# A change to a kernel

A Trainium2 kernel in raw Bass. Each change is traced through the code before it is run; then its result is given, and at the end why.

## The inputs

From the reference program:

~~~python
kernel_name = 'mk_vit_tower_postln_d2_tok_img768_r4_0d3096'
~~~

The reference program's inputs, by name, type and shape:

~~~text
x: float32 [64, 96, 96, 3]
L0_tok_W_proj: float32 [768, 192]
L0_tok_b_proj: float32 [192]
L0_tok_pos_table: float32 [36, 192]
L0_attn_W_Q: float32 [12, 192, 64]
L0_attn_b_Q: float32 [12, 64]
L0_attn_W_K: float32 [12, 192, 64]
L0_attn_b_K: float32 [12, 64]
L0_attn_W_V: float32 [12, 192, 64]
L0_attn_b_V: float32 [12, 64]
L0_attn_W_O: float32 [12, 64, 192]
L0_attn_b_O: float32 [192]
L0_ffn_gumbel_weights: float32 [3]
L0_ffn_n1l_g: float32 [192]
L0_ffn_n1l_b: float32 [192]
L0_ffn_n1s_g: float32 [192]
L0_ffn_n1s_b: float32 [192]
L0_ffn_w_qkv: float32 [192, 576]
L0_ffn_w_proj: float32 [192, 192]
L0_ffn_b_proj: float32 [192]
L0_ffn_n2l_g: float32 [192]
L0_ffn_n2l_b: float32 [192]
L0_ffn_n2s_g: float32 [192]
L0_ffn_n2s_b: float32 [192]
L0_ffn_w_fc1: float32 [192, 768]
L0_ffn_b_fc1: float32 [768]
L0_ffn_w_fc2: float32 [768, 192]
L0_ffn_b_fc2: float32 [192]
L1_attn_w_qkv: float32 [576, 192]
L1_attn_b_qkv: float32 [576]
L1_attn_w_proj: float32 [192, 192]
L1_attn_b_proj: float32 [192]
L1_ffn_router_w: float32 [192, 8]
L1_ffn_w_gate: float32 [8, 192, 192]
L1_ffn_w_up: float32 [8, 192, 192]
L1_ffn_w_down: float32 [8, 192, 192]
L1_ffn_ws_gate: float32 [192, 768]
L1_ffn_ws_up: float32 [192, 768]
L1_ffn_ws_down: float32 [768, 192]
L1_ffn_sg_w: float32 [192, 1]
L1_ffn_sg_b: float32 [1]
~~~

## The kernel

This version passes the check below. Parts that the changes do not touch are left out, as marked.

~~~python
from contextlib import ExitStack
import numpy as np
import concourse.bass as bass
import concourse.mybir as mybir
F32 = mybir.dt.float32
F32R = mybir.dt.float32r
U32 = mybir.dt.uint32
ALU = mybir.AluOpType
ACT = mybir.ActivationFunctionType
AX = mybir.AxisListType
P = 128
IMAGES, SIDE, PATCH = 64, 96, 16
SEQ = (SIDE // PATCH) ** 2
TOK = IMAGES * SEQ
D = 192
DB = D - P
PATCH_K = PATCH * PATCH * 3
HEADS = 12
# ... lines 19 to 23 left out
UNIT = 2 * SEQ
# ... lines 25 to 27 left out
WIDE = UNITS * UNIT
HB = HEADS // 2
MT = 128
# ... lines 31 to 34 left out
NT = TOK // P
RING = 9
QP = 64 + SEQ
# ... lines 38 to 65 left out
        last = nc.tensor.matmul(out, weights[:, cols], toks[:, :], start=(group == 0 and n == 0),
                                stop=(group == 2 and n == 2), skip_group_check=True)
# ... lines 68 to 109 left out
        emit(sp, [stage[0] for stage in stages])
# ... lines 111 to 125 left out
class FirstTokens:
    def __init__(self, nc, psum, ident, neg_half, rows_, x, banks, ready, norm=None, room=None):
        self.nc, self.ident, self.neg_half, self.rows, self.ready, self.norm = nc, ident, neg_half, rows_, ready, norm
# ... lines 129 to 139 left out
        self.mean_var = part(at + 18, 6).rearrange("p (t n) -> p t n", t=3)
        self.var, self.rstd = part(at + 24, 3), part(at + 27, 3)
    ROOM = 3 * D + 2 * MW + 30
    def statistics(self, dve, S):
# ... lines 144 to 148 left out
        for t in range(3):
            wait_apart(dve, S["next_stats_ready"], t + 1)
            self.nc.vector.bn_aggr(self.mean_var[:, t, :], self.stats[:, t, :]).then_inc(S["next_mean_ready"], 1)
# ... lines 152 to 179 left out
    def scale(self, act, S):
        pass
    def round(self, act, S):
# ... lines 183 to 191 left out
        nc.scalar.activation(self.a_hi, self.x_a, ACT.Copy).then_inc(S["next_rounded"], 1)
        nc.scalar.activation(self.b[0:DB, :], self.x_b, ACT.Copy).then_inc(S["next_rounded"], 1)
# ... lines 194 to 198 left out
class FirstGroupedTokens(FirstTokens):
    ROOM = 3 * D + 2 * MW + 30
    def __init__(self, nc, psum, ident, neg_half, rows_, x, banks, ready, norm, room):
        self.nc, self.ident, self.neg_half, self.rows, self.ready, self.norm = nc, ident, neg_half, rows_, ready, norm
# ... lines 203 to 208 left out
        self.mean_var = room[:, at + 18:at + 24].rearrange("p (t n) -> p t n", t=3)
        self.var, self.rstd = room[:, at + 24:at + 27], room[:, at + 27:at + 30]
# ... lines 211 to 217 left out
    def scale(self, act, S):
# ... lines 219 to 221 left out
        nc.scalar.activation(self.x_a, self.turned_a, ACT.Identity, bias=ba, scale=ga).then_inc(S["next_affine"], 1)
        nc.scalar.activation(self.x_b, self.turned_b, ACT.Identity, bias=bb, scale=gb).then_inc(S["next_affine"], 1)
    def round(self, act, S):
        nc, x = self.nc, self.x
        act.wait_ge(S["next_affine"], 2)
        nc.scalar.activation(x.first[0:DB, :], self.x_a[0:DB], ACT.Copy).then_inc(S["next_rounded"], 1)
        nc.scalar.activation(x.mid[DB:TILE, :], self.x_a[DB:TILE], ACT.Copy).then_inc(S["next_rounded"], 1)
        nc.scalar.activation(x.last_hi[:, :], self.x_b, ACT.Copy).then_inc(S["next_rounded"], 1)
        nc.scalar.activation(x.mid[0:32, :], self.x_a[DB:TILE], ACT.Copy).then_inc(S["next_rounded"], 1)
# ... lines 231 to 237 left out
def keep_going(nc, out, ident, constants, times):
    for _ in range(times):
        nc.tensor.matmul(out[:, 0:2 * D], ident[:, :], constants, start=True, stop=True)
def wide_stage(nc, kept, small, psum, ident, neg_half, name, rings, make_following, h_tok, w_q, w_k, w_v, w_o, bias, q_bias, k_bias, out_bias):
    groups, units = TOK // WIDE, TOK // UNIT
    per_group, chunks = units // groups, 6
    steps = units + 3
# ... lines 245 to 249 left out
    def ready_tiles(k):
        done = [min(units, max(0, j - 2)) * UNIT // P for j in (k - 1, k)]
        return list(range(done[0], done[1]))
# ... lines 253 to 261 left out
    with Sems(nc, name, kept) as S, ExitStack() as ctx:
        def sb(nm, shape, dt=F32):
            return ctx.enter_context(nc.sbuf_tensor(f"{name}_{nm}", shape, dt))
# ... lines 265 to 274 left out
        prob_t = [sb(f"prob_t{p}", [UNIT, HEADS, UNIT]) for p in range(2)]
        z_t = sb("z_t", [P, chunks, z_ring])
        stats, mean_var = sb("stats", [P, NT, 6]), sb("mean_var", [P, NT, 2])
        var_eps, rstd = sb("var_eps", [P, NT]), sb("rstd", [P, NT])
        def bank(b):
            return psum[:, b * BANK:(b + 1) * BANK]
# ... lines 281 to 288 left out
        def turned_ps(p):
# ... lines 290 to 297 left out
        last = per_group * (groups - 1)
# ... lines 299 to 310 left out
        def _(pool):
            def out_pow(t):
                pool.wait_ge(S["var_ready"], t + 1)
                nc.gpsimd.tensor_tensor(rstd[:, t:t + 1], var_eps[:, t:t + 1], neg_half[:, 0:1], ALU.pow
                                        ).then_inc(S["rstd_ready"], 1)
# ... lines 316 to 357 left out
        def _(pe):
# ... lines 359 to 459 left out
            for k in range(steps):
# ... lines 461 to 479 left out
                if k == units + 1:
                    pe.wait_ge(S["scores_taken"], units)
# ... lines 482 to 494 left out
        def _(act):
            def round_x(g):
# ... lines 497 to 499 left out
                nc.scalar.activation(a_hi[:, at], bank(0)[:, 0:n], ACT.Copy).then_inc(S["x_rounded"], 1)
                nc.scalar.activation(b_x[0:DB, at], bank(1)[0:DB, 0:n], ACT.Copy).then_inc(S["x_rounded"], 1)
            def copy_q(g, c):
                act.wait_ge(S["q_done"], chunks * g + c + 1)
                if g >= 2:
                    act.wait_ge(S["scores_done"], per_group * (g - 1))
                nc.scalar.activation(q[g % 2][:, c, 0:WIDE], q_bank(c), ACT.Identity,
                                     bias=q_bias[:, c:c + 1], scale=1 / 8).then_inc(S["q_copied"], 1)
            def copy_k_low(g, n):
                act.wait_ge(S["k_done"], chunks * g + n + 1)
                if g >= 2:
                    act.wait_ge(S["scores_done"], per_group * (g - 1))
                else:
                    act.wait_ge(S["keys_cleared"], g + 1)
                nc.scalar.activation(k_diag[g % 2][0:DB, n, 0, :], k_bank(n)[0:DB, :], ACT.Identity,
                                     bias=k_bias[0:DB, n:n + 1]).then_inc(S["k_low_copied"], 1)
# ... lines 516 to 573 left out
        def _(dve):
            def split_x(g):
# ... lines 576 to 578 left out
                nc.vector.tensor_tensor(a_lo[:, at], bank(0)[:, 0:n], a_hi[:, at].bitcast(F32), ALU.subtract)
                nc.vector.tensor_tensor(b_x[DB:P, at], bank(1)[0:DB, 0:n], b_x[0:DB, at].bitcast(F32), ALU.subtract
                                        ).then_inc(S["x_split"], 1)
            def copy_k_high(g, n):
                dve.wait_ge(S["k_done"], chunks * g + n + 1)
                if g >= 2:
                    dve.wait_ge(S["scores_done"], per_group * (g - 1))
# ... lines 586 to 589 left out
            def take_scores(k):
# ... lines 591 to 594 left out
                nc.vector.tensor_tensor(pr, scores_ps[0:QP], mask, ALU.add).then_inc(S["scores_taken"], 1)
# ... lines 596 to 599 left out
            def sum_up(k):
# ... lines 601 to 610 left out
                nc.vector.reciprocal(recip[k % 2][64:QP, :, 1], row_sum[64:QP, :]).then_inc(S["recip_ready"], 1)
            def add_residual(t):
# ... lines 613 to 619 left out
                nc.vector.bn_aggr(mean_var[:, t, :], stats[:, t, :]).then_inc(S["mean_ready"], 1)
                dve.wait_ge(S["mean_ready"], t + 1)
                nc.vector.tensor_scalar(var_eps[:, t:t + 1], mean_var[:, t, 1:2], EPS, None, ALU.add
                                        ).then_inc(S["var_ready"], 1)
            def post_norm(t):
                dve.wait_ge(S["rstd_ready"], t + 1)
                nc.vector.tensor_scalar(h_tok[:, t, :], h_tok[:, t, :], mean_var[:, t, 0:1], rstd[:, t:t + 1],
                                        ALU.subtract, ALU.mult).then_inc(S["y_ready"], 1)
# ... lines 628 to 630 left out
            for k in range(steps):
                g, j = k // per_group + 1, k % per_group
                if j == 0 and g < groups:
                    split_x(g)
                if 1 <= k <= units:
                    sum_up(k - 1)
                if k < units:
# ... lines 638 to 641 left out
                for t in ready_tiles(k - 1):
                    post_norm(t)
                for t in ready_tiles(k):
# ... lines 645 to 652 left out
            for t in ready_tiles(steps - 1):
                post_norm(t)
def narrow_stage(nc, S, ctx, psum, ident, neg_half, name, rings, following, h_tok, y_tok, w, out_ws, head_mask, qk_bias, k_bias_by_head,
                 bias_hk, norms, postnorm, side=None):
    groups, units = TOK // WIDE, TOK // UNIT
    per_group = units // groups
    steps = units + 3
# ... lines 660 to 665 left out
    def ready_tiles(k):
        done = [min(units, max(0, j - 2)) * UNIT // P for j in (k - 1, k)]
        return list(range(done[0], done[1]))
    last, first_tiles = per_group * (groups - 1), tiles_upto(0)
    def sb(nm, shape, dt=F32):
        return ctx.enter_context(nc.sbuf_tensor(f"{name}_{nm}", shape, dt))
# ... lines 672 to 678 left out
    prob = [sb(f"prob{p}", [QP, HEADS, SEQ]) for p in range(3)]
    row_max = [sb(f"row_max{p}", [QP, HEADS]) for p in range(2)]
    row_sum = sb("row_sum", [QP, HEADS])
    recip = [sb(f"recip{p}", [QP, HEADS]) for p in range(2)]
    prob_t = [sb(f"prob_t{p}", [3 * SEQ, 4, 2, SEQ]) for p in range(2)]
# ... lines 684 to 689 stand in the diff
        pre_stats, pre_mv = sb("pre_stats", [P, NT, 6]), sb("pre_mv", [P, NT, 2])
        pre_var, pre_rstd = sb("pre_var", [P, NT]), sb("pre_rstd", [P, NT])
    def bank(b):
        return psum[:, b * BANK:(b + 1) * BANK]
# ... lines 694 to 700 stand in the diff
        return slice((t * P) % z_ring, (t * P) % z_ring + P)
    def ring_span(ts):
        at = (ts[0] % RING) * P
# ... lines 704 to 707 left out
    def sync(sp):
        if side:
            side.load_step(sp, 0)
        def spread_values(g):
# ... lines 712 to 714 left out
            else:
                sp.wait_ge(S["mixed"], per_group * (g - 1))
# ... lines 717 to 724 left out
        if side:
            side.load_step(sp, 1)
        for k in range(steps):
            if k > last + 4:
                yield "tail"
            g, j = k // per_group + 1, k % per_group
            if g < groups and j == 3:
# ... lines 732 to 739 stand in the diff
        def pre_pow(g):
            ts = new_tiles(g)
            pool.wait_ge(S["pre_var_ready"], g)
            cols = slice(ts[0], ts[-1] + 1)
            nc.gpsimd.tensor_tensor(pre_rstd[:, cols], pre_var[:, cols], neg_half[:, 0:len(ts)], ALU.pow
                                    ).then_inc(S["pre_rstd_ready"], 1)
        def out_pow(t):
# ... lines 747 to 752 stand in the diff
            nc.gpsimd.tensor_tensor(pr, pr, recip[k % 2][:, :].rearrange("p (h a) -> p h a", a=1)
                                    .to_broadcast([QP, HEADS, SEQ]), ALU.mult
                                    ).then_inc(S["normalised"], 1)
        def shift(k):
            pool.wait_ge(S["max_done"], k + 1)
            pr = prob[k % 3][:, :, :]
            nc.gpsimd.tensor_tensor(pr, pr, row_max[k % 2][:, :].rearrange("p (h a) -> p h a", a=1)
                                    .to_broadcast([QP, HEADS, SEQ]), ALU.subtract
                                    ).then_inc(S["shifted"], 1)
# ... lines 762 to 767 stand in the diff
                pre_pow(1)
            nc.gpsimd.memset(values_bd[p][:, :, :], 0.0).then_inc(S["values_cleared"], 1)
            pool.wait_ge(S["values_cleared"], 2 * p + 1)
# ... lines 771 to 773 left out
        for k in range(steps):
            if k > last + 4:
                yield "tail"
            g, j = k // per_group, k % per_group
            if bias_hk is not None and k < units:
                shift(k)
            if 1 <= k <= units:
# ... lines 781 to 783 left out
            if side and j == 2 and g < side.steps:
                side.split_a(pool, g)
            if side and j == 3 and g < side.steps:
                side.split_b(pool, g)
            if postnorm:
                for t in ready_tiles(k):
# ... lines 790 to 792 left out
    def tensor(pe):
# ... lines 794 to 834 left out
        def scores(k):
            g, u = k // per_group, k % per_group
# ... lines 837 to 850 left out
                last = nc.tensor.matmul(ps[64 * a:64 * a + m, 1], q_b[g % 2][:, at:at + m],
                                        keys_b[g % 2][:, :, at:at + SEQ], start=True, stop=True)
            last.then_inc(S["scores_done"], 1)
        def turn(k):
# ... lines 855 to 864 stand in the diff
            g, u = k // per_group, k % per_group
            if u == 0:
                pe.wait_ge(S[f"values_ready{g % 2}"], 16 * 9 * (g // 2 + 1))
            pe.wait_ge(S["turned_copied"], k + 1)
# ... lines 869 to 871 left out
            for a in range(2):
                i = 2 * u + a
                v = values_bd[g % 2][:, 3 * (i % 3) + i // 3, :].rearrange("p (n m) -> p n m", n=4)
                for n in range(4):
                    r, m = 64 * (n % 2), 64 if k == 0 else 49
                    last = nc.tensor.matmul(ps[r:r + m, n // 2, a * SEQ:(a + 1) * SEQ], v[:, n, 0:m],
                                            prob_t[k % 2][:, n, a, :], start=True, stop=True)
            last.then_inc(S["mixed"], 1)
        def project_out(t):
# ... lines 881 to 883 left out
            w_o = out_ws[t * len(out_ws) // NT]
# ... lines 885 to 889 left out
        keep_going(nc, bank(2), ident, out_ws[0][:, 0:2, :], 2)
# ... lines 891 to 893 left out
        for k in range(steps):
            if k > last + 3:
                yield "tail"
            g, j = k // per_group + 1, k % per_group
            if k < units:
# ... lines 899 to 905 stand in the diff
                keep_going(nc, bank(6), ident, out_ws[0][:, 0:2, :], 2)
            if g < groups:
                if j == 0:
# ... lines 909 to 917 left out
            if 2 <= k < units + 2:
                turn(k - 2)
            for t in ready_tiles(k):
                project_out(t)
            if k == last + 1:
# ... lines 923 to 929 stand in the diff
            n, at = len(ts) * P, ring_span(ts)
            act.wait_ge(S["x_transposed"], g)
            if prenorm:
# ... lines 933 to 935 left out
                nc.scalar.activation(aff_a[:, 0:n], bank(0)[:, 0:n], ACT.Identity, bias=ba, scale=ga
                                     ).then_inc(S["x_affine"], 1)
                nc.scalar.activation(aff_b[:, 0:n], bank(1)[0:DB, 0:n], ACT.Identity, bias=bb, scale=gb
                                     ).then_inc(S["x_affine"], 1)
                act.wait_ge(S["x_affine"], 2 * g)
                nc.scalar.activation(a_hi[:, at], aff_a[:, 0:n], ACT.Copy).then_inc(S["x_rounded"], 1)
                nc.scalar.activation(b_x[0:DB, at], aff_b[:, 0:n], ACT.Copy).then_inc(S["x_rounded"], 1)
            else:
                nc.scalar.activation(a_hi[:, at], bank(0)[:, 0:n], ACT.Copy).then_inc(S["x_rounded"], 1)
                nc.scalar.activation(b_x[0:DB, at], bank(1)[0:DB, 0:n], ACT.Copy
                                     ).then_inc(S["x_rounded"], 1)
        def copy_q(g, c):
            act.wait_ge(S["qk_done"], 3 * g + c + 1)
            if g >= 2:
                act.wait_ge(S["scores_done"], per_group * (g - 1))
# ... lines 951 to 953 left out
            if qk_bias is None:
                ins = nc.scalar.activation(out[0:n, 0:WIDE], bank(0)[0:n, 0:WIDE], ACT.Copy, scale=0.25)
            else:
                ins = nc.scalar.activation(out[0:n, 0:WIDE], bank(0)[0:n, 0:WIDE], ACT.Identity,
                                           bias=qk_bias[0:n, c:c + 1], scale=0.25)
            ins.then_inc(S["q_a_copied" if c == 0 else "q_b_copied"], 1)
        def mask_keys_a(g, heads):
            act.wait_ge(S["qk_done"], 3 * g + 2)
            if g >= 2:
                act.wait_ge(S["scores_done"], per_group * (g - 1))
            for h in heads:
                out, mask = keys_a[g % 2][:, h, :], head_mask[:, h:h + 1]
                if qk_bias is None:
                    ins = nc.scalar.activation(out, bank(1)[:, 0:WIDE], ACT.Copy, scale=mask)
                else:
                    ins = nc.scalar.activation(out, bank(1)[:, 0:WIDE], ACT.Identity,
                                               bias=k_bias_by_head[:, h:h + 1], scale=mask)
                ins.then_inc(S["keys_a_made"], 1)
        def copy_v(g, n):
# ... lines 973 to 976 left out
            nc.scalar.activation(v_tok[0:m, :, n, :],
                                 bank((n + 1) % 2)[0:m, 0:D].rearrange("p (j e) -> p j e", j=3), ACT.Copy
# ... lines 979 to 981 left out
            nc.scalar.activation(prob[k % 3][:, :, :], prob[k % 3][:, :, :], ACT.Exp
                                 ).then_inc(S["exp_done"], 1)
        def copy_turned(k):
# ... lines 985 to 991 stand in the diff
            over = k * UNIT + UNIT - 1 - z_ring
            if over >= 0:
                act.wait_ge(S["out_done"], over // P + 1)
            at = (k * UNIT) % z_ring
            n = min(UNIT, z_ring - at)
            ins = nc.scalar.activation(z_t[:, :, at:at + n], z_ps[:, :, 0:n], ACT.Copy)
# ... lines 998 to 1003 stand in the diff
            copy_v(0, n)
        for k in range(steps):
            if k > last + 4:
                yield "tail"
            g, j = k // per_group + 1, k % per_group
            if 1 <= k <= units:
# ... lines 1010 to 1020 left out
                    for n in range(3):
                        copy_v(g, n)
            if side and j == 1 and g <= side.steps:
# ... lines 1024 to 1029 stand in the diff
                mask_keys_a(g, range(2, 4))
            if k == last + 1:
# ... lines 1032 to 1037 stand in the diff
            for t in ts:
                nc.vector.bn_stats(pre_stats[:, t, :], h_tok[:, t, :]).then_inc(S["pre_stats_ready"], 1)
            for t in ts:
                wait_apart(dve, S["pre_stats_ready"], t + 1 - first_tiles)
# ... lines 1042 to 1046 left out
        def pre_norm(g):
# ... lines 1048 to 1052 left out
            for t in ts:
                last = nc.vector.tensor_scalar(x_hat[:, t % RING, :], h_tok[:, t, :], pre_mv[:, t, 0:1],
                                               pre_rstd[:, t:t + 1], ALU.subtract, ALU.mult)
            last.then_inc(S["x_hat_ready"], 1)
        def split_x(g):
# ... lines 1058 to 1061 left out
            nc.vector.tensor_tensor(a_lo[:, at], a, a_hi[:, at].bitcast(F32), ALU.subtract)
            nc.vector.tensor_tensor(b_x[DB:P, at], b, b_x[0:DB, at].bitcast(F32), ALU.subtract
                                    ).then_inc(S["x_split"], 1)
        def spread_masked(out, keys, mask, bias):
            both = [keys.rearrange("p (a n) -> p a n", a=1).to_broadcast(list(out.shape)),
                    mask.rearrange("p (h a) -> p h a", a=1).to_broadcast(list(out.shape))]
            if bias is None:
                return nc.vector.tensor_tensor(out, both[0], both[1], ALU.mult)
            return nc.vector.scalar_tensor_tensor(out=out, in0=both[0], scalar=bias, in1=both[1],
                                                  op0=ALU.add, op1=ALU.mult)
# ... lines 1072 to 1075 left out
        def mask_keys_b(g):
            dve.wait_ge(S["qk_done"], 3 * g + 3)
            if g >= 2:
                dve.wait_ge(S["scores_done"], per_group * (g - 1))
# ... lines 1080 to 1083 left out
        def take_scores(k):
# ... lines 1085 to 1087 left out
            ps, pr, mx = scores_ps(k)[0:QP], prob[k % 3][:, :, :], row_max[k % 2][:, :]
# ... lines 1089 to 1096 left out
            else:
                nc.vector.tensor_reduce(mx.rearrange("p (s h) -> p s h", s=3), ps, axis=AX.X, op=ALU.max).then_inc(S["max_done"], 1)
                dve.wait_ge(S["max_done"], k + 1)
                ins = nc.vector.tensor_tensor(pr_sets, ps, mx.rearrange("p (s h a) -> p s h a", s=3, a=1)
                                              .to_broadcast([QP, 3, 4, SEQ]), ALU.subtract)
# ... lines 1102 to 1111 left out
        def add_residual(t):
            dve.wait_ge(S["out_done"], t + 1)
            ins = nc.vector.tensor_tensor(y_tok[:, t, :], out_ps, h_tok[:, t, :], ALU.add)
            ins.then_inc(S["attn_added"], 1)
            if not postnorm:
                return
            dve.wait_ge(S["attn_added"], t + 1)
            nc.vector.bn_stats(stats[:, t, :], y_tok[:, t, :]).then_inc(S["stats_ready"], 1)
            wait_apart(dve, S["stats_ready"], t + 1)
            nc.vector.bn_aggr(mean_var[:, t, :], stats[:, t, :]).then_inc(S["mean_ready"], 1)
# ... lines 1122 to 1132 stand in the diff
            pre_stat(1)
            pre_norm(1)
        for k in range(steps):
            if k > last + 4:
                yield "tail"
            g, j = k // per_group, k % per_group
            if k < units:
                take_scores(k)
            if 1 <= k <= units:
# ... lines 1142 to 1144 left out
            if j == 2 and g + 1 < groups:
                mask_keys_b(g + 1)
            if prenorm and g + 2 < groups:
                if j == 1:
# ... lines 1149 to 1156 stand in the diff
                following.statistics(dve, S)
            if k == last:
# ... lines 1159 to 1166 stand in the diff
    def sb(nm, shape, dt=F32):
        return ctx.enter_context(nc.sbuf_tensor(f"{name}_{nm}", shape, dt))
    w_dn_s = [sb(f"w_dn_s{n}", [P, HID // P, D // (n + 1)]) for n in range(3)]
# ... lines 1170 to 1193 left out
    pre_mv, mean_var = sb("pre_mv", [MT, 2, 3, 2]), sb("mean_var", [MT, 3, 2])
    pre_var, pre_rstd = sb("pre_var", [MT, 2, 3]), sb("pre_rstd", [MT, 2, 3])
    var_eps, rstd = sb("var_eps", [MT, 3]), sb("rstd", [MT, 3])
    def bank(b):
        return psum[:, b * BANK:(b + 1) * BANK]
# ... lines 1199 to 1207 left out
    def gpsimd(pool):
# ... lines 1209 to 1225 left out
        def out_pow(i, t):
            pool.wait_ge(S["var_ready"], 3 * i + t + 1)
            nc.gpsimd.tensor_tensor(rstd[:, t:t + 1], var_eps[:, t:t + 1], neg_half[:, 0:1], ALU.pow
                                    ).then_inc(S["rstd_ready"], 1)
# ... lines 1230 to 1250 left out
    def tensor(pe):
# ... lines 1252 to 1271 left out
        def up(j, of=range(HID // P)):
            for c in of:
                if j == 0 and c == 0:
                    pe.wait_ge(front["next_split"], 1)
                    pe.wait_ge(front["next_rounded"], 4)
                    side.split_done(pe, HID // D)
# ... lines 1278 to 1345 left out
    def scalar(act):
        def round_x(part, j):
            i = part * share + j
            act.wait_ge(S["x_affine"], 2 * i - 1)
            nc.scalar.activation(xs.first[0:DB, :], x_aff_a[0:DB, :], ACT.Copy).then_inc(S["x_rounded"], 1)
            nc.scalar.activation(xs.mid[DB:TILE, :], x_aff_a[DB:TILE, :], ACT.Copy).then_inc(S["x_rounded"], 1)
            nc.scalar.activation(xs.mid[0:32, :], x_aff_a[DB:TILE, :], ACT.Copy).then_inc(S["x_rounded"], 1)
            act.wait_ge(S["x_affine"], 2 * i)
            nc.scalar.activation(xs.last_hi[:, :], x_aff_b[:, :], ACT.Copy).then_inc(S["x_rounded"], 1)
        def gelu(part, j, of):
            for n in of:
                act.wait_ge(S["up_done"], before(part, j) + n + 1)
                c = chunk_of(n) if part == 1 else n
                nc.scalar.activation(hid_step(n), bank(n % 3)[:, 0:MW], ACT.Gelu,
                                     bias=b_up[:, c:c + 1]).then_inc(S["gelu_done"], 1)
# ... lines 1361 to 1371 left out
    def vector(dve):
# ... lines 1373 to 1391 left out
        def split_x(part, j):
# ... lines 1393 to 1401 left out
            nc.vector.tensor_tensor(xs.first[DB:P, :], x_aff_a[0:DB, :], xs.first[0:DB, :].bitcast(F32),
                                    ALU.subtract).then_inc(S["x_split"], 1)
            dve.wait_ge(S["x_rounded"], 4 * i - 2)
            nc.vector.tensor_tensor(xs.mid[32:DB, :], x_aff_a[DB:TILE, :], xs.mid[DB:TILE, :].bitcast(F32),
                                    ALU.subtract).then_inc(S["x_split"], 1)
            dve.wait_ge(S["x_rounded"], 4 * i)
            nc.vector.tensor_tensor(xs.last_lo[:, :], x_aff_b[:, :], xs.last_hi[:, :].bitcast(F32),
                                    ALU.subtract).then_inc(S["x_split"], 1)
        def add_residual(i, t):
# ... lines 1411 to 1419 left out
            nc.vector.bn_aggr(mean_var[:, t, :], stats[:, t, :]).then_inc(S["mean_ready"], 1)
# ... lines 1421 to 1423 left out
        def post_norm(i, t):
            dve.wait_ge(S["rstd_ready"], 3 * i + t + 1)
            nc.vector.tensor_scalar(h_tok[:, 3 * i + t, :], h_tok[:, 3 * i + t, :], mean_var[:, t, 0:1], rstd[:, t:t + 1],
                                    ALU.subtract, ALU.mult).then_inc(S["y_ready"], 1)
# ... lines 1428 to 1445 left out
        def scale_down():
            side.down_landed(dve)
            for n in range(3):
                nc.vector.tensor_scalar(w_dn_s[n][:, :, :], w_dn[:, :, 0:D // (n + 1)], g[:, n:n + 1], None,
                                        ALU.mult).then_inc(S["down_scaled"], 1)
# ... lines 1451 to 1463 left out
def moe_stage(nc, kept, psum, ident, neg_half, name, rings, h_rows, rows_2, dst, w_gu, w_router, sg_bias, w_dn_shared,
# ... lines 1465 to 1468 left out
    last = iters - 1
# ... lines 1470 to 1475 left out
    with Sems(nc, name, kept) as S, ExitStack() as ctx:
        def sb(nm, shape, dt=F32):
            return ctx.enter_context(nc.sbuf_tensor(f"{name}_{nm}", shape, dt))
# ... lines 1479 to 1490 left out
        both, earlier = sb("both", [P, NT + 1, EXPERTS]), sb("earlier", [P, NT + 1, EXPERTS])
        pre_tanh, tanh = sb("pre_tanh", [P, 2, NT]), sb("tanh", [P, 2, NT])
        plus, minus = sb("plus", [P, 2, NT]), sb("minus", [P, 2, NT])
# ... lines 1494 to 1512 left out
        stats, mean_var = picked[:, :, 0:6], picked[:, :, 6:8]
        var_eps, rstd = sb("var_eps", [P, NT]), sb("rstd", [P, NT])
        minus_mean, shift = slot_f[:, 0, :], slot_f[:, 1, :]
        def bank(b):
            return psum[:, b * BANK:(b + 1) * BANK]
# ... lines 1518 to 1529 left out
        def _(sp):
# ... lines 1531 to 1549 left out
            for k, i in enumerate(done_order[:-1]):
                sp.wait_ge(S["y_ready"], 3 * k + 3)
                sp.dma_start(dst(i), acc[:, 3 * i:3 * i + 3, :]).then_inc(S["y_stored"], 16)
            for t in range(3):
                n = 3 * done_order[-1] + t
                sp.wait_ge(S["y_ready"], 3 * (iters - 1) + t + 1)
                sp.dma_start(dst(done_order[-1])[:, t, :], acc[:, n, :]).then_inc(S["y_stored"], 16)
            sp.wait_ge(S["y_stored"], 16 * (iters + 2))
        @block.gpsimd
        def _(pool):
            def out_pow(i):
                now, k = slice(3 * i, 3 * i + 3), done_order.index(i)
                pool.wait_ge(S["var_ready"], 2 * k + 2)
                nc.gpsimd.tensor_tensor(rstd[:, now], var_eps[:, now], neg_half[:, :], ALU.pow
                                        ).then_inc(S["rstd_ready"], 1)
                pool.wait_ge(S["rstd_ready"], k + 1)
                nc.gpsimd.tensor_tensor(shift[:, now], minus_mean[:, now], rstd[:, now], ALU.mult
                                        ).then_inc(S["shift_ready"], 1)
# ... lines 1568 to 1767 left out
        def _(act):
            def round_x(i):
                act.wait_ge(S["x_transposed"], i)
                x, toks = x_of(i)
                nc.scalar.activation(x.a_hi[:, toks], bank(6)[:, 0:MW], ACT.Copy).then_inc(S["x_rounded"], 1)
                nc.scalar.activation(x.b[0:DB, toks], bank(7)[0:DB, 0:MW], ACT.Copy).then_inc(S["x_rounded"], 1)
            def copy_routed(i):
# ... lines 1775 to 1777 left out
                nc.scalar.activation(routed[i % 2][:, :], bank(5)[0:10, 0:MW], ACT.Copy).then_inc(S["routed_copied"], 1)
# ... lines 1779 to 1790 left out
            def round_rows(j):
# ... lines 1792 to 1795 left out
                nc.scalar.activation(t_hi[j % 3][:, :], ps[:, 0:P], ACT.Copy).then_inc(S["t_rounded"], 1)
                nc.scalar.activation(t_b[j % 3][0:DB, :], ps[0:DB, P:2 * P], ACT.Copy).then_inc(S["t_rounded"], 1)
# ... lines 1798 to 1802 left out
            def weigh_out(j):
# ... lines 1804 to 1806 left out
                nc.scalar.activation(out[j % out_ring][:, :], bank(4 + j % 2)[:, 0:D], ACT.Copy,
                                     scale=x_in[j % x_ring][:, D + 1:D + 2]).then_inc(S["out_ready"], 1)
            for i in range(iters):
# ... lines 1810 to 1814 left out
                nc.scalar.activation(rows_2[:, now, 0:D], h_rows[:, now, 0:D], ACT.Copy).then_inc(S["rows_copied"], 1)
            for i in range(1, ahead):
                silus(i)
            for i in range(ahead, iters):
                now = slice(3 * i, 3 * i + 3)
                nc.scalar.activation(acc[:, now, :], h_rows[:, now, 0:D], ACT.Copy).then_inc(S["residual_kept"], 1)
# ... lines 1821 to 1829 left out
            def normalise(i):
                act.wait_ge(S["shift_ready"], done_order.index(i) + 1)
                for t in range(3 * i, 3 * i + 3):
                    nc.scalar.activation(acc[:, t, :], acc[:, t, :], ACT.Identity, bias=shift[:, t:t + 1],
                                         scale=rstd[:, t:t + 1]).then_inc(S["y_ready"], 1)
# ... lines 1835 to 1838 left out
        def _(dve):
            def split_x(i):
# ... lines 1841 to 1844 left out
                nc.vector.tensor_tensor(x.b[DB:P, toks], bank(7)[0:DB, 0:MW], x.b[0:DB, toks].bitcast(F32),
                                        ALU.subtract).then_inc(S["x_split"], 1)
# ... lines 1847 to 1888 left out
            def place():
# ... lines 1890 to 1897 left out
                nc.vector.tensor_tensor(below[:, :, :], wide(tiles_of[:, :], EXPERTS, "outer"), upto_e[:, :, :],
                                        ALU.mult).then_inc(S["tiles_ready"], 1)
# ... lines 1900 to 1935 left out
            def multiply(i, c):
# ... lines 1937 to 1946 left out
                nc.vector.tensor_tensor(hid_of(i)[:, c, :], bank(2 * (c % 2) + 1)[:, 0:MW],
                                        silu[c % 2][:, :], ALU.mult).then_inc(S["hid_ready"], 1)
# ... lines 1949 to 1957 left out
            def split_rows(j):
# ... lines 1959 to 1961 left out
                nc.vector.tensor_tensor(t_b[j % 3][DB:P, :], ps[0:DB, P:2 * P], t_b[j % 3][0:DB, :].bitcast(F32),
                                        ALU.subtract).then_inc(S["t_split"], 1)
# ... lines 1964 to 1987 left out
            def finish(i):
# ... lines 1989 to 1995 left out
                for n, t in enumerate(range(3 * i, 3 * i + 3)):
                    wait_apart(dve, S["stats_ready"], 3 * k + n + 1)
                    nc.vector.bn_aggr(mean_var[:, t, :], stats[:, t, :]).then_inc(S["mean_ready"], 1)
# ... lines 1999 to 2085 left out
def embed_stage(nc, kept, following, psum, name, patches_t, tok_w, pos_rows, b_rows, h_tok, jobs, prepare):
    chunks, banks = PATCH_K // P, 6
    batches = [[0], [1]] + [[t, t + 1] for t in range(2, NT, 2)]
    with Sems(nc, name, kept) as S, ExitStack() as ctx:
        def sb(nm, shape, dt=F32):
            return ctx.enter_context(nc.sbuf_tensor(f"{name}_{nm}", shape, dt))
# ... lines 2092 to 2190 left out
class SideWeights:
    def __init__(self, nc, S, sb, name, parts, loads):
        self.nc, self.S, self.parts, self.loads, self.steps = nc, S, parts, loads, len(parts)
# ... lines 2194 to 2196 left out
        grouped = [n for w, _, _, n in parts if isinstance(w, GroupedWeights)]
        self.raw_mid = [sb(f"{name}_raw_mid{p}", [TILE, max(grouped)]) for p in range(2)] if grouped else None
    def rounded_upto(self, i):
# ... lines 2200 to 2208 stand in the diff
        eng.wait_ge(self.S["split"], 2 * steps)
    def load_step(self, sp, i):
        if i >= 2:
# ... lines 2212 to 2221 left out
    def round_step(self, act, i):
# ... lines 2223 to 2225 left out
        if self.is_grouped(i):
            nc.scalar.activation(w.mid[:, cols], self.raw_mid[i % 2][:, 0:n], ACT.Copy).then_inc(self.S["rounded"], 1)
            nc.scalar.activation(w.first_hi[:, cols], self.raw_a[i % 2][:, 0:n], ACT.Copy).then_inc(self.S["rounded"], 1)
            nc.scalar.activation(w.last_hi[:, cols], self.raw_b[i % 2][0:TILE, 0:n], ACT.Copy
                                 ).then_inc(self.S["rounded"], 1)
            return
        nc.scalar.activation(w.a_hi[:, cols], self.raw_a[i % 2][:, 0:n], ACT.Copy).then_inc(self.S["rounded"], 1)
        nc.scalar.activation(w.b_hi[:, cols], self.raw_b[i % 2][:, 0:n], ACT.Copy).then_inc(self.S["rounded"], 1)
    def split_a(self, pool, i):
        nc, (w, _, at, n) = self.nc, self.parts[i]
        cols = slice(at, at + n)
        if self.is_grouped(i):
            nc.gpsimd.memset(w.first_lo[:, cols].bitcast(F32), 0.0).then_inc(self.S["low_cleared"], 1)
            pool.wait_ge(self.S["rounded"], self.rounded_upto(i))
            nc.gpsimd.tensor_tensor(w.last_lo[:, cols], self.raw_b[i % 2][0:TILE, 0:n], w.last_hi[:, cols].bitcast(F32),
                                    ALU.subtract).then_inc(self.S["split"], 1)
# ... lines 2242 to 2244 left out
        nc.gpsimd.tensor_tensor(w.a_lo[:, cols], self.raw_a[i % 2][:, 0:n], w.a_hi[:, cols].bitcast(F32),
                                ALU.subtract).then_inc(self.S["split"], 1)
    def split_b(self, pool, i):
        nc, (w, _, at, n) = self.nc, self.parts[i]
        cols = slice(at, at + n)
        if self.is_grouped(i):
            low = slice(0, TILE - DB)
            nc.gpsimd.tensor_tensor(w.mid[low, cols], self.raw_mid[i % 2][low, 0:n], w.mid[low, cols].bitcast(F32),
                                    ALU.subtract)
            pool.wait_ge(self.S["low_cleared"], i + 1)
            nc.gpsimd.tensor_tensor(w.first_lo[0:DB, cols], self.raw_a[i % 2][0:DB, 0:n],
                                    w.first_hi[0:DB, cols].bitcast(F32), ALU.subtract).then_inc(self.S["split"], 1)
            return
        pool.wait_ge(self.S["low_cleared"], i + 1)
        nc.gpsimd.tensor_tensor(w.b_lo[0:DB, cols], self.raw_b[i % 2][0:DB, 0:n], w.b_hi[0:DB, cols].bitcast(F32),
                                ALU.subtract).then_inc(self.S["split"], 1)
PADS = 4
def build(nc, x, tok_w, tok_b, pos, wq1, wk1, wv1, w_qkv2, w_fc1, w_fc2, w_qkv3, columns_dram,
# ... lines 2263 to 2267 left out
    with top:
        def sb(nm, shape, dt=F32):
            return top.enter_context(nc.sbuf_tensor(nm, shape, dt))
        psum = top.enter_context(nc.psum_tensor("psum", [P, 8 * BANK], F32))
        ident = sb("ident", [P, P])
# ... lines 2273 to 2283 left out
        bias3 = sb("bias3", [QP, HEADS, SEQ])
# ... lines 2285 to 2290 left out
        with ExitStack() as early:
            def esb(nm, shape, dt=F32):
                return early.enter_context(nc.sbuf_tensor(nm, shape, dt))
# ... lines 2294 to 2298 left out
            def fsb(nm, shape, dt=F32):
                return first.enter_context(nc.sbuf_tensor(nm, shape, dt))
            w_o1 = fsb("w_o1", [P, 6, D])
            bias1 = fsb("bias1", [QP, SEQ])
# ... lines 2303 to 2308 left out
            def prepare(S, ssb):
                distance = ssb("distance", [QP, SEQ])
                distance_neg = ssb("distance_neg", [QP, SEQ])
                head_mask8 = ssb("head_mask8", [P, 8])
                loads = [(vectors[:, 0:3 * D + 4], rows(vectors_dram, P))]
                at = 0
                for t in (w_o1, w_o2, w_o3):
                    n = t.shape[1]
                    loads.append((t[:, :, :], w_out_dram.rearrange("c p n -> p c n")[:, at:at + n, :]))
# ... lines 2318 to 2332 left out
                def tensor(pe):
                    pe.wait_ge(S["small_loaded"], 16 * len(loads))
# ... lines 2335 to 2371 left out
                def vector(dve):
                    dve.wait_ge(S["small_loaded"], 16 * len(loads))
# ... lines 2374 to 2443 left out
        with ExitStack() as late:
# ... lines 2445 to 2448 left out
            loads = [(w_dn_shared[:, :, :], ws_down.rearrange("(c p) n -> p c n", p=P)),
                     (w_dn[:, :, 0, :], by_row[0:P]), (w_dn[0:DB, :, 1, :], by_row[P:D]),
                     (w_dn[DB:P, :, 1, :], by_row[P:D])]
            with Sems(nc, "attn3", late_kept) as S3, Sems(nc, "side3", late_kept) as S_side, ExitStack() as ctx:
                side = SideWeights(nc, S_side, lsb, "side3", [(w_gu, w_gu_dram, i * n, n) for i in range(TOK // WIDE)],
# ... lines 2454 to 2534 left out
~~~

## The check

Each version is built for the chip and then run in the instruction-level simulator with its race detector on. The run must end, and the outputs must be finite and agree with the reference within bounds. A version can fail by a data race, a semaphore race, a deadlock, NaN or inf, wrong values, a read of memory that it has not written, or a refusal by the build. The simulator fills memory that was never written with NaN and refuses most reads of bytes that still belong to an earlier tile.

## Change 1, to the kernel above

~~~diff
--- before.py
+++ after.py
@@ -684,6 +684,7 @@
     z_t = sb("z_t", [P, 2, z_ring])
     stats, mean_var = sb("stats", [P, NT, 6]), sb("mean_var", [P, NT, 2])
     var_eps, rstd = sb("var_eps", [P, NT]), sb("rstd", [P, NT])
+    mean_shift, minus = (sb(nm, [P, 2]) for nm in ("mean_shift", "minus"))
     if prenorm:
         x_hat = sb("x_hat", [P, RING, D])
         aff_a, aff_b = sb("aff_a", [P, 3 * P]), sb("aff_b", [DB, 3 * P])
@@ -694,7 +695,8 @@
     def scores_ps(k):
         two = psum[:, (2 + 2 * (k % 2)) * BANK:(4 + 2 * (k % 2)) * BANK]
         return two.rearrange("p (s n) -> p s n", s=4)[:, 0:3, 0:4 * SEQ].rearrange("p s (h n) -> p s h n", h=4)
-    turned_ps = bank(6).rearrange("p (g a n) -> p g a n", g=4, a=2)
+    def turned_bank(k):
+        return bank(6) if k < units - 2 else bank(2 + 2 * (k % 2))
     z_ps = bank(6)[:, 0:2 * UNIT].rearrange("p (c n) -> p c n", c=2)
     out_ps = bank(7)[:, 0:D]
     def z_cols(t):
@@ -732,8 +734,8 @@
                 spread_values(g)
             if side and j == 3 and g + 1 < side.steps:
                 side.load_step(sp, g + 1)
-            if side and k == per_group + 2:
-                side.load_down(sp)
+            if side and j == 3 and 2 <= g < 2 + len(side.loads):
+                side.load_down(sp, g - 2)
         if side:
             side.down_landed(sp)
     def gpsimd(pool):
@@ -747,6 +749,13 @@
             pool.wait_ge(S["var_ready"], t + 1)
             nc.gpsimd.tensor_tensor(rstd[:, t:t + 1], var_eps[:, t:t + 1], neg_half[:, 0:1], ALU.pow
                                     ).then_inc(S["rstd_ready"], 1)
+            pool.wait_ge(S["rstd_ready"], t + 1)
+            n = t % 2
+            nc.gpsimd.tensor_tensor(mean_shift[:, n:n + 1], mean_var[:, t, 0:1], rstd[:, t:t + 1], ALU.mult
+                                    ).then_inc(S["shift_scaled"], 1)
+            pool.wait_ge(S["shift_scaled"], t + 1)
+            nc.gpsimd.tensor_tensor(var_eps[:, t:t + 1], mean_shift[:, n:n + 1], minus[:, 0:1], ALU.mult
+                                    ).then_inc(S["shift_ready"], 1)
         def normalise(k):
             pool.wait_ge(S["recip_ready"], k + 1)
             pr = prob[k % 3][:, :, :]
@@ -762,6 +771,8 @@
         for p in range(2):
             nc.gpsimd.memset(q_a[p][:, WIDE:], 0.0).then_inc(S["pads_cleared"], 1)
             nc.gpsimd.memset(q_b[p][:, :], 0.0).then_inc(S["pads_cleared"], 1)
+        if postnorm:
+            nc.gpsimd.memset(minus[:, :], -1.0)
         def clear(p):
             nc.gpsimd.memset(keys_b[p][:, :, :], 0.0).then_inc(S["keys_b_cleared"], 1)
             if prenorm and p == 1:
@@ -855,10 +866,11 @@
             pe.wait_ge(S["normalised"], k + 1)
             if k >= 1:
                 pe.wait_ge(S["turned_copied"], k)
+            if 1 <= k < units - 2:
                 pe.wait_ge(S["z_copied"], k)
             flat = prob[k % 3][:, :, :].rearrange("p h n -> p (h n)")
             for n in range(4):
-                last = nc.tensor.transpose(bank(6)[0:3 * SEQ, n * P:n * P + QP],
+                last = nc.tensor.transpose(turned_bank(k)[0:3 * SEQ, n * P:n * P + QP],
                                            flat[:, n * 3 * SEQ:(n + 1) * 3 * SEQ], ident[0:QP, 0:QP])
             last.then_inc(S["turned"], 1)
         def mix(k):
@@ -899,7 +911,7 @@
                 scores(k)
             if postnorm and k >= units + 1:
                 pe.wait_ge(S["scores_taken"], units)
-                keep_going(nc, bank(2), ident, out_ws[0][:, 0:2, :], k - units)
+                keep_going(nc, bank(3), ident, out_ws[0][:, 0:2, :], k - units)
             if k >= 3:
                 mix(k - 3)
             if k == 1:
@@ -923,7 +935,7 @@
                 pe.wait_ge(S["v_copied"], 3 * groups)
                 following.turn(pe, S)
         if postnorm:
-            keep_going(nc, bank(2), ident, out_ws[0][:, 0:2, :], 2)
+            keep_going(nc, bank(3), ident, out_ws[0][:, 0:2, :], 2)
     def scalar(act):
         def round_x(g):
             ts = new_tiles(g)
@@ -985,7 +997,7 @@
             act.wait_ge(S["turned"], k + 1)
             if k >= 2:
                 act.wait_ge(S["mixed"], k - 1)
-            nc.scalar.activation(prob_t[k % 2][:, :, :, :], turned_ps[0:3 * SEQ, :, :, 0:SEQ], ACT.Copy
+            nc.scalar.activation(prob_t[k % 2][:, :, :, :], turned_bank(k).rearrange("p (g a n) -> p g a n", g=4, a=2)[0:3 * SEQ, :, :, 0:SEQ], ACT.Copy
                                  ).then_inc(S["turned_copied"], 1)
         def copy_z(k):
             act.wait_ge(S["mixed"], k + 1)
@@ -998,6 +1010,10 @@
             if n < UNIT:
                 ins = nc.scalar.activation(z_t[:, :, 0:UNIT - n], z_ps[:, :, n:UNIT], ACT.Copy)
             ins.then_inc(S["z_copied"], 1)
+        def post_norm(t):
+            act.wait_ge(S["shift_ready"], t + 1)
+            nc.scalar.activation(y_tok[:, t, :], y_tok[:, t, :], ACT.Identity, bias=var_eps[:, t:t + 1],
+                                 scale=rstd[:, t:t + 1]).then_inc(S["y_ready"], 1)
         copy_q(0, 0)
         copy_q(0, 2)
         for n in range(3):
@@ -1024,6 +1040,9 @@
                 side.round_step(act, g - 1)
             if 2 <= k < units + 2:
                 copy_turned(k - 2)
+            if postnorm:
+                for t in ready_tiles(k - 1):
+                    post_norm(t)
             if g < groups and j == 1:
                 mask_keys_a(g, range(2))
             if g < groups and j == 2:
@@ -1032,6 +1051,9 @@
                 following.scale(act, S)
             if k == last + 2:
                 following.round(act, S)
+        if postnorm:
+            for t in ready_tiles(steps - 1):
+                post_norm(t)
     def vector(dve):
         def pre_stat(g):
             ts = new_tiles(g)
@@ -1122,11 +1144,6 @@
             dve.wait_ge(S["mean_ready"], t + 1)
             nc.vector.tensor_scalar(var_eps[:, t:t + 1], mean_var[:, t, 1:2], EPS, None, ALU.add
                                     ).then_inc(S["var_ready"], 1)
-        def post_norm(t):
-            if postnorm:
-                dve.wait_ge(S["rstd_ready"], t + 1)
-                nc.vector.tensor_scalar(y_tok[:, t, :], y_tok[:, t, :], mean_var[:, t, 0:1], rstd[:, t:t + 1],
-                                        ALU.subtract, ALU.mult).then_inc(S["y_ready"], 1)
         mask_keys_a0()
         mask_keys_b(0)
         if prenorm:
@@ -1149,8 +1166,6 @@
                     pre_stat(g + 2)
                 if j == 2:
                     pre_norm(g + 2)
-            for t in ready_tiles(k - 1):
-                post_norm(t)
             for t in ready_tiles(k):
                 add_residual(t)
             if k == last - 1:
@@ -1159,8 +1174,6 @@
                 following.normalise(dve, S)
             if k == last + 3:
                 following.split(dve, S)
-        for t in ready_tiles(steps - 1):
-            post_norm(t)
     return sync, gpsimd, tensor, scalar, vector
 def mlp_stage(nc, S, ctx, front, side, psum, ident, neg_half, name, xs, after, h_tok, x_tok, n_iter, w_up, b_up, w_dn, g, b_dn, b_dn_s,
               norm_large, norm_small, sorted_rows, pads_written):
@@ -2200,9 +2213,9 @@
         return sum(3 if self.is_grouped(n) else 2 for n in range(i + 1))
     def is_grouped(self, i):
         return isinstance(self.parts[i][0], GroupedWeights)
-    def load_down(self, sp):
-        for dst, src in self.loads:
-            sp.dma_start(dst, src).then_inc(self.S["down_loaded"], 16)
+    def load_down(self, sp, n):
+        dst, src = self.loads[n]
+        sp.dma_start(dst, src).then_inc(self.S["down_loaded"], 16)
     def down_landed(self, eng):
         eng.wait_ge(self.S["down_loaded"], 16 * len(self.loads))
     def split_done(self, eng, steps):
~~~

### Trace

1. Hunks in order:
- Adds `mean_shift`, `minus`, each [P, 2] fp32, to every narrow stage.
- `turned_ps` (bank 6) becomes `turned_bank(k)`: bank 6 below units-2, then bank 2 or 4.
- `load_down` is spread: one DMA per group step, semaphore `down_loaded`.
- Pool `out_pow` gains two multiplies, with `shift_scaled` and `shift_ready`. Pool also memsets `minus`.
- `turn` limits its `z_copied` wait to 1 <= k < units-2 and writes `turned_bank(k)`.
- Both postnorm `keep_going` calls move from bank 2 to bank 3.
- `copy_turned` reads `turned_bank(k)`.
- `post_norm` moves from Vector to Scalar, with bias `var_eps`, scale `rstd`, increment `y_ready`. The Vector version goes.
- `load_down(self, sp, n)` takes an index.

2. Sizes. TOK = 64*36 = 2304, NT = 18, UNIT = 72, units = 32. `values_bd` is indexed by `3 * (i % 3) + i // 3` with i = 2u+a. That fits eight images a group: per_group 4, groups 8, WIDE 288, last 28, steps 35. So turned banks are 6 for k = 0..29, bank 2 for k = 30 and bank 4 for k = 31.

3. Does turn(30) overwrite scores not yet read? scores(30) lies in banks 2 and 3, and Vector's take_scores(30) reads it. turn(30) is issued at PE step 32 after `pe.wait_ge(S["normalised"], 31)`. Pool's normalise(30) waits `recip_ready` 31, which follows take_scores(30) on Vector. turn(31) at step 33 needs normalised 32, which likewise follows take_scores(31) in banks 4 and 5. No later scores exist, since `if k < units` ends at 31. The old contents are finished with.

4. Extent: n*P+QP peaks at 384+100 = 484 of 512 fp32, one bank. The rearranged read takes `[0:3*SEQ, :, :, 0:SEQ]`; column 64a+36 within each 128 is at most 100. The shapes match `prob_t` [108, 4, 2, 36].

5. Does dropping `z_copied` at k = 30, 31 expose bank 6? mix(29) at step 32 writes bank 6. turn(29) at step 31 had waited z_copied 29, so z 0..28 are out, and mix(29) waits turned_copied 30. mix(30) at step 33 needs copy_z(29) finished. It waits turned_copied 31, from copy_turned(30) on Scalar. Previously turn(30) waited z_copied 30 and copy_turned(30) waited turned 31, so Scalar had to issue copy_z(29) before copy_turned(30), or the earlier version would have hung. The Trainium skill (PSUM page) gives the Scalar queue as strict FIFO. Seeing turned_copied 31 therefore means copy_z(29) was issued earlier on that FIFO. The same holds for mix(31) with copy_z(30) and turned_copied 32. Three lines of `mix` are left out and may wait on `z_copied` directly.

6. Do the fill matmuls collide with the turned data? At step 33 PE waits scores_taken 32 and writes bank 3, columns 0..383. copy_turned(30) may still be reading bank 2, and turn(31) uses bank 4. Bank 3 held only part of scores(30), already taken. The last call comes after that wait too. Leaving these calls in bank 2 would have destroyed turn(30); the edit prevents it.

7. Another stage overlapping the tail: PE yields "tail" at k > 31, steps 32 to 34. Formerly the narrow stage used banks 6 and 7 there, apart from the fills. turn(30) and turn(31) now use banks 2 and 4. The MLP's `gelu` reads `bank(n % 3)`, banks 0, 1, 2. Could an `up` chunk in bank 2 be issued around turn(30)? The order depends on `emit` and on the MLP's issue of `up`, both left out, as are further waits in `up`. The printed waits, `next_split`, `next_rounded` and `split_done`, do not name the turned copies. This stays open as the main hazard and is not proved.

8. New Pool chain. t = 0: var_ready 1, pow writes rstd, rstd_ready 1; mean*rstd into column 0, shift_scaled 1; times -1 into `var_eps[:, 0]`, shift_ready 1. t = 1 uses column 1. t = 2 rewrites column 0, whose reader was the t = 0 multiply; Pool has since waited for shift_scaled 2, incremented by an instruction issued after that reader. Overwriting `var_eps` is safe, as the pow that read it is complete. t = 17 ends at 18 for each. Operands are SBUF fp32 [P, 1], legal for Pool. `mean_var` was written by bn_aggr before var_ready, through the mean_ready wait.

9. Is `minus` written before it is read? The memset carries no increment. After it come the `values_bd` memset and `pool.wait_ge(S["values_cleared"], 2 * p + 1)` on the same engine. Reader and writer also cover the same partitions, so the same core handles both. It is written whenever postnorm holds, and only then is `out_pow` needed.

10. Scalar `post_norm`: y*rstd + (-mean*rstd) equals the former (y-mean)*rstd. `y_tok` was written and read by Vector before mean_ready, hence before shift_ready. [P, 1] bias and scale are permitted operands, and Identity is already in use.

11. Could Scalar hang there? At step k it waits on tiles of ready_tiles(k-1). These need Vector's add_residual and PE's project_out of step k-1, plus Pool's out_pow. Those rest on Scalar work issued by step k-1 or earlier in step k. The tile counts telescope: ready_tiles(34) = [17], handled by the closing loop, so y_ready still reaches 18. The removed Vector wait on rstd_ready guarded only the removed instruction. Pool's placing of `out_pow` is partly left out; the loop `for t in ready_tiles(k)` is printed.

12. `load_down`: sync has g = k//4+1, so j == 3 with g = 2..5 gives k = 7, 11, 15, 19 for the four attn3 loads. All are before k = 34, and `down_landed` waits 16*4 = 64. Up to seven loads would fit (g = 8 at k = 31). No reader waits on a partial count.

13. Weighing: the post-norm move, the loads and the fills close on printed waits. The riskiest new access is turn(30) into bank 2. Inside the stage, `pe.wait_ge(S["normalised"], k + 1)` closes it; against an overlapping MLP the deciding emission order is not printed. The forecast is a pass, with a PSUM race through bank 2 as the chief alternative.

Verdict before the run: it passes the check (chance of passing: 64 in 100).

### Result

The version failed with a data race.

~~~text
PsumBankConflict: PSUM bank conflict (core 0): Activation READ(psum) and the earlier PE WRITE(psum) both use PSUM bank 2, partitions 0-31, and nothing orders them: the earlier instruction is PE instruction #2974 and engine Activation is only synchronized with PE instructions through #2968.
Prior Instruction I-6523 :  PE Matmult out=[dt.float32@psum_set+1024:[[4096, 128], [1, 384]]] in=[dt.float32r@mlp_x_last_hi_set:[[384, 96], [1, 384]], dt.float32r@w_up2_last_lo_set+256:[[768, 96], [1, 128]]] start_tensor_calc=False stop_tensor_calc=True tile_size=(128, 128) tile_position=(0, 0)  update:S[mlp_up_done]++1
Current Instruction I-7646 : ACT Activation wait:S[attn2_mixed]>=29 out=[dt.float32@attn2_prob_t0_set:[[288, 108], [1, 288]]] in=[dt.float32@psum_set+1024:[[4096, 108], [64, 8], [1, 36]], 0, 1, 0] func=ActivationFunctionType.Copy  update:S[attn2_turned_copied]++1
~~~

## Trying a fix

Step 7 of the trace left this fault open. The message's Prior Instruction is an MLP `up` matmul in PSUM bank 2, `mlp_up_done`; the current one, `attn2_turned_copied`, is `copy_turned(30)` reading the rows from `turned_bank(30)`. The repair keeps bank 6 and its `z_copied` wait for stages without `postnorm`.

~~~diff
--- before.py
+++ after.py
@@ -697,5 +697,5 @@
         return two.rearrange("p (s n) -> p s n", s=4)[:, 0:3, 0:4 * SEQ].rearrange("p s (h n) -> p s h n", h=4)
     def turned_bank(k):
-        return bank(6) if k < units - 2 else bank(2 + 2 * (k % 2))
+        return bank(6) if not postnorm or k < units - 2 else bank(2 + 2 * (k % 2))
     z_ps = bank(6)[:, 0:2 * UNIT].rearrange("p (c n) -> p c n", c=2)
     out_ps = bank(7)[:, 0:D]
@@ -867,5 +867,5 @@
             if k >= 1:
                 pe.wait_ge(S["turned_copied"], k)
-            if 1 <= k < units - 2:
+            if k >= 1 and (not postnorm or k < units - 2):
                 pe.wait_ge(S["z_copied"], k)
             flat = prob[k % 3][:, :, :].rearrange("p h n -> p (h n)")
~~~

With `postnorm` false, turns 30 and 31 return to bank 6 behind `z_copied`, as in the passing version, so the MLP keeps bank 2. The postnorm stage keeps the new banks; its earlier tail fills in bank 2 make an overlapping MLP there unlikely. Remaining risks are left-out lines: readers of `y_tok` after the move to Scalar, and the space or order of the spread loads. None of these looks likely to fail. Chance of passing: 84 in 100.

The patched version passed the check.

The pass bears out that attn2 has no `postnorm`, on which the patch rested although that call is left out; otherwise the patch would have changed nothing there. It cures the fault in the simulator, and the patched version was not run on a chip. It gives up the early turns 30 and 31 in attn2, which wait on `z_copied` again; postnorm stages keep them. The new second condition was not tested alone.

## Why change 1 failed

The deciding rule, from the message and the Trainium skill's PSUM page, is that two engines may not use one bank and quadrant with nothing to order them.

Before the change `turned_ps` was always bank 6, outside the banks 0 to 2 that `gelu` reads as `bank(n % 3)`. No order between an MLP `up` matmul and the turned copy was needed. The change put turn(30) into bank 2 and added none: `copy_turned(30)` waits only on `turned` and `mixed`, and no printed wait of `up` names `turned_copied`.

A chip could be harmed: that page gives `PSUM_COLLISION` with wrong reads, and a later matmul could also overwrite the turned probabilities.

The trace in hindsight. Step 7 reached the place and named the banks of `gelu`, but left it open, and step 13 then forecast a pass.

The printed code gave more to go on. With `if k > last + 3: yield "tail"` PE gives way at steps 32, 33 and 34, and turn(30) is issued at step 32, so MLP matmuls can follow it at the next yield.

Step 6 is right that the fills' move to bank 3 keeps the fills off turn(30), but those fills run only in postnorm stages. attn2, where the fault arose, is not one, as the pass of the patched version shows, so the step says nothing about the writer that the message names. Steps 3 and 4, on scores and extent, hold on recount.

To carry over. When a change moves PSUM data to a bank that was free within its own stage, list which banks and quadrants the overlapping stage reads or writes while the two stages interleave, and require either a place outside that list or waits that order the two.
